# Attention phase: deeper softmax ring and transpose lag, a third score bank, and an output projection cut into smaller pieces over one PSUM bank

A Trainium2 kernel in raw Bass, reviewed for correctness before it was run.

## The reference

~~~python
import numpy as np
import jax
import jax.numpy as jnp
def _softmax(x, axis=-1):
    return jax.nn.softmax(x, axis=axis)
def _gelu(x):
    return jax.nn.gelu(x, approximate=True)
def _silu(x):
    return jax.nn.silu(x)
def _sigmoid(x):
    return jax.nn.sigmoid(x)
def _layernorm(x, axis=-1, eps=1e-05):
    m = jnp.mean(x, axis=axis, keepdims=True)
    v = jnp.var(x, axis=axis, keepdims=True)
    return (x - m) / jnp.sqrt(v + eps)
def _scatter_add(tgt, idx, src, axis=0):
    return tgt.at[idx].add(src)
def _segment_sum(src, seg, n):
    return jax.ops.segment_sum(src, seg, n)
kernel_name = 'mk_xattn_ffn_d1_seqx_r2_276421'
def setup_inputs(seed: int=0):
    np.random.seed(seed)
    _w = jnp.asarray
    def _rec_inputs():
        import jax
        import jax.numpy as jnp
        _rk = jax.random.key(seed)
        x = -0.0002928 + 1 * jax.random.normal(jax.random.fold_in(_rk, 1), (8, 1024, 512), jnp.float32)
        _lenS = 1024 - jax.random.randint(jax.random.fold_in(_rk, 7), (8,), 0, max(1, 1024 // 4) + 1, jnp.int32)
        _lenS2 = 1024 - jax.random.randint(jax.random.fold_in(_rk, 8), (8,), 0, max(1, 1024 // 4) + 1, jnp.int32)
        _ctx_1024P = jax.random.normal(jax.random.fold_in(_rk, 11), (8, 16, 512), jnp.float32)
        _ctx_1024c = jax.random.dirichlet(jax.random.fold_in(_rk, 511), 0.3 * jnp.ones((16,), jnp.float32), (8, 1024))
        _ctx_1024t = jnp.einsum('bsk,bkd->bsd', _ctx_1024c, _ctx_1024P)
        _ctx_1024t = _ctx_1024t * jax.lax.rsqrt(jnp.mean(jnp.square(_ctx_1024t)) + 1e-12) * 0.953939
        ctx_1024 = -1.39393e-06 + 0.999914 * (_ctx_1024t + 0.3 * jax.random.normal(jax.random.fold_in(_rk, 611), (8, 1024, 512), jnp.float32))
        return (x, ctx_1024)
    x, ctx_1024 = _rec_inputs()
    def _L0_xattn_setup():
        import jax, jax.numpy as jnp
        import numpy as np
        D_MODEL = 512
        N_HEADS = 16
        D_K = D_MODEL // N_HEADS
        WINDOW = 128
        NEG = -1000000000.0
        key = jax.random.key(seed)
        ks = jax.random.split(key, 11)
        B, S = (2, 1024)
        scale = 1.0 / np.sqrt(D_MODEL)
        inp = {'Q': jax.random.normal(ks[0], (B, S, D_MODEL), jnp.float32), 'K': jax.random.normal(ks[1], (B, S, D_MODEL), jnp.float32), 'V': jax.random.normal(ks[2], (B, S, D_MODEL), jnp.float32), 'Wq': jax.random.normal(ks[3], (D_MODEL, D_MODEL), jnp.float32) * scale, 'bq': jnp.zeros((D_MODEL,), jnp.float32), 'Wk': jax.random.normal(ks[4], (D_MODEL, D_MODEL), jnp.float32) * scale, 'bk': jnp.zeros((D_MODEL,), jnp.float32), 'Wv': jax.random.normal(ks[5], (D_MODEL, D_MODEL), jnp.float32) * scale, 'bv': jnp.zeros((D_MODEL,), jnp.float32), 'Wo': jax.random.normal(ks[6], (D_MODEL, D_MODEL), jnp.float32) * scale, 'bo': jnp.zeros((D_MODEL,), jnp.float32)}
        return inp
    _L0_xattn_all = _L0_xattn_setup()
    _L0_xattn_in = {k: v for k, v in _L0_xattn_all.items() if k in ('Wq', 'bq', 'Wk', 'bk', 'Wv', 'bv', 'Wo', 'bo')}
    del _L0_xattn_all
    def _L0_ffn_setup():
        import jax, jax.numpy as jnp
        import numpy as np
        DMODEL = 512
        N_EXPERTS = 16
        EXPERT_SIZE = 128
        K = 4
        key = jax.random.key(seed)
        k1, k2, k3, k4 = jax.random.split(key, 4)
        std_sel = 1.0 / np.sqrt(DMODEL)
        std_val = 1.0 / np.sqrt(N_EXPERTS * EXPERT_SIZE)
        return {'x': jax.random.normal(k1, (4, 1024, DMODEL), dtype=jnp.float32), 'expert_sel': jax.random.normal(k2, (N_EXPERTS, DMODEL), dtype=jnp.float32) * std_sel, 'keys': jax.random.normal(k3, (N_EXPERTS, DMODEL, EXPERT_SIZE), dtype=jnp.float32) * std_sel, 'values': jax.random.normal(k4, (N_EXPERTS, EXPERT_SIZE, DMODEL), dtype=jnp.float32) * std_val, 'route_scale': jnp.ones((1,), dtype=jnp.float32)}
    _L0_ffn_all = _L0_ffn_setup()
    _L0_ffn_in = {k: v for k, v in _L0_ffn_all.items() if k in ('expert_sel', 'keys', 'values', 'route_scale')}
    del _L0_ffn_all
    return {'x': x, 'ctx_1024': ctx_1024, 'L0_xattn_Wq': _L0_xattn_in['Wq'], 'L0_xattn_bq': _L0_xattn_in['bq'], 'L0_xattn_Wk': _L0_xattn_in['Wk'], 'L0_xattn_bk': _L0_xattn_in['bk'], 'L0_xattn_Wv': _L0_xattn_in['Wv'], 'L0_xattn_bv': _L0_xattn_in['bv'], 'L0_xattn_Wo': _L0_xattn_in['Wo'], 'L0_xattn_bo': _L0_xattn_in['bo'], 'L0_ffn_expert_sel': _L0_ffn_in['expert_sel'], 'L0_ffn_keys': _L0_ffn_in['keys'], 'L0_ffn_values': _L0_ffn_in['values'], 'L0_ffn_route_scale': _L0_ffn_in['route_scale']}
def reference(x, ctx_1024, L0_xattn_Wq, L0_xattn_bq, L0_xattn_Wk, L0_xattn_bk, L0_xattn_Wv, L0_xattn_bv, L0_xattn_Wo, L0_xattn_bo, L0_ffn_expert_sel, L0_ffn_keys, L0_ffn_values, L0_ffn_route_scale):
    import jax
    import jax.numpy as jnp
    def _L0_xattn_ref(Q, K, V, Wq, bq, Wk, bk, Wv, bv, Wo, bo):
        import jax, jax.numpy as jnp
        import numpy as np
        D_MODEL = 512
        N_HEADS = 16
        D_K = D_MODEL // N_HEADS
        WINDOW = 128
        NEG = -1000000000.0
        B, S, _ = Q.shape
        q = Q @ Wq + bq
        k = K @ Wk + bk
        v = V @ Wv + bv
        q = q.reshape(B, S, N_HEADS, D_K).transpose(0, 2, 1, 3)
        k = k.reshape(B, S, N_HEADS, D_K).transpose(0, 2, 1, 3)
        v = v.reshape(B, S, N_HEADS, D_K).transpose(0, 2, 1, 3)
        scores = jnp.einsum('bhqd,bhkd->bhqk', q, k) / jnp.sqrt(jnp.float32(D_K))
        rel = jnp.arange(S)[None, :] - jnp.arange(S)[:, None]
        win = (rel >= -WINDOW) & (rel <= WINDOW)
        scores = jnp.where(win[None, None], scores, NEG)
        probs = jax.nn.softmax(scores, axis=-1)
        out = jnp.einsum('bhqk,bhkd->bhqd', probs, v)
        out = out.transpose(0, 2, 1, 3).reshape(B, S, D_MODEL)
        return out @ Wo + bo
    def _L0_ffn_ref(x, expert_sel, keys, values, route_scale):
        import jax, jax.numpy as jnp
        import numpy as np
        DMODEL = 512
        N_EXPERTS = 16
        EXPERT_SIZE = 128
        K = 4
        sel_logits = jnp.einsum('btd,ed->bte', x, expert_sel)
        sel_probs = jax.nn.sigmoid(sel_logits)
        _, sel_index = jax.lax.top_k(sel_probs, K)
        sel_val = jnp.take_along_axis(sel_probs, sel_index, axis=-1)
        sel_val = sel_val / jnp.clip(sel_val.sum(-1, keepdims=True), 1e-09)
        sel_val = sel_val * route_scale
        scores_all = jax.nn.relu(jnp.einsum('btd,edh->bteh', x, keys))
        values_all = jnp.einsum('bteh,ehv->btev', scores_all, values)
        sel_idx_exp = sel_index[..., None]
        selected = jnp.take_along_axis(values_all, sel_idx_exp, axis=2)
        out = (selected * sel_val[..., None]).sum(axis=2)
        return out
    x = x + _L0_xattn_ref(_layernorm(x, axis=-1), ctx_1024, ctx_1024, L0_xattn_Wq, L0_xattn_bq, L0_xattn_Wk, L0_xattn_bk, L0_xattn_Wv, L0_xattn_bv, L0_xattn_Wo, L0_xattn_bo)
    x = x + _L0_ffn_ref(_layernorm(x, axis=-1), L0_ffn_expert_sel, L0_ffn_keys, L0_ffn_values, L0_ffn_route_scale)
    return x
_drawn_inputs = setup_inputs
def setup_inputs(seed=0):
    import zlib
    import numpy as np
    out = dict(_drawn_inputs(seed))
    spreads = {'L0_xattn_bq': (0.0, 0.361),
     'L0_xattn_bk': (0.0, 0.8),
     'L0_xattn_bv': (0.0, 0.1),
     'L0_xattn_bo': (0.0, 0.1)}
    factors = {}
    for name, (base, spread) in spreads.items():
        noise = np.random.default_rng([zlib.crc32(name.encode()), seed]).standard_normal(out[name].shape)
        drawn = base * np.exp(spread * noise) if base else spread * noise
        out[name] = jnp.asarray(drawn.astype(out[name].dtype))
    for name, factor in factors.items():
        out[name] = (out[name] * factor).astype(out[name].dtype)
    return out
~~~

## The kernel before

This version passed the check below.

Parts that the change does not touch are left out, as marked.

~~~python
from contextlib import ExitStack
import concourse.bass as bass
from concourse import mybir
ALU = mybir.AluOpType
ACT = mybir.ActivationFunctionType
F32 = mybir.dt.float32
F32R = mybir.dt.float32r
BF16 = mybir.dt.bfloat16
AX_X = mybir.AxisListType.X
P = 128
B, SEQ, D = 8, 1024, 512
HEADS, DK = 16, 32
C = D // P
NT = SEQ // P
HG = P // DK
TILES = C * NT
GROUP = NT * HG
UNITS = C * GROUP
HALF = SEQ // 2
NE, TOPK = 16, 4
BLK = 512
NB = B * SEQ // BLK
TB = BLK // P
EPS = 1e-5
SCALE = 1.0 / float(DK) ** 0.5
MASKED = -1e30
BIG = 3e38
CREDIT = 64
LAG = 6
RING = 8
NSM = 4
NQT = 4
NBANK = 8
NSTAGE = 4
PRODUCTS = ((0, 0), (0, 1), (1, 0))
LOAD_QK = 16 * 6
LOAD_IN = 16 * 2
class Steps:
    def __init__(self, items):
        self.items = items
        self.total = {}
        self.ordinal = {}
        self.seen = {}
        for it in items:
            self.seen[it] = dict(self.total)
            self.total[it[0]] = self.total.get(it[0], 0) + 1
            self.ordinal[it] = self.total[it[0]]
class Count:
    def __init__(self, steps, before):
        self.steps, self.before = steps, before
    def upto(self, item, back=0):
# ... lines 52 to 54 left out
def leave(job):
    out = [] if job[0] == "v" else [("round", *job)]
    return out + [("evac", *job)] + ([("store", *job)] if job[0] in ("qk", "v") else [])
def project_steps(par, prepare_next, load_next):
    jobs = [("qk", par, g, q) for g in range(C) for q in "qk"] + [("v", par, t) for t in range(TB)]
# ... lines 60 to 66 left out
    for n, job in enumerate(jobs):
        for it in at.pop(n, []) + [("job", *job)]:
            items.append(it)
            if it[0] == "job":
                for earlier in waiting:
                    items += leave(earlier)
                waiting = [it[1:]]
    assert not at
# ... lines 75 to 79 left out
        for what in ("tc", "tx"):
            items += [("job", what, 0, t)] + leave((what, 0, t))
    return Steps(items + [("settle",)])
def attention_steps(mine, after, ahead):
    at = {}
    def put(slot, *steps):
        at.setdefault(slot, []).extend(steps)
    def exists(n):
        return mine if n >= 0 else after
    if mine:
        if not after:
            put(-1, ("load_qk", 0), ("load_v", 0))
        for g in range(C if ahead else C - 1):
            put(g * GROUP, ("load_qk", g + 1))
            put(g * GROUP + 12, ("load_v", g + 1))
        put(UNITS - 36, ("o_move",))
    if after:
        put(0, ("load_res", 0), ("load_res", 1))
        put(5, ("res_bias", 0))
        put(9, ("res_bias", 1))
        for t in range(NT):
            s0 = 12 + 9 * t
            for third in range(3):
                put(s0 + third, ("out", t, third))
            put(s0 + 3, ("out_evac", t), ("store", t))
            if t + 2 < NT:
                put(s0 + 3, ("load_res", t + 2))
                put(s0 + 11, ("res_bias", t + 2))
    items = []
    for s in range(-1, UNITS):
        if s >= 0:
            if mine:
                items += [("score", s)]
            if s % 2 and exists(s - 3):
                items += [("invert", (s - 3) // 2), ("norm", s - 3), ("norm", s - 2)]
            if exists(s - LAG):
                items += [("turn", s - LAG)]
            u = s - LAG - 2
            if u % HG == HG - 1 and exists(u):
                tile = u // HG
                t = tile % NT
                items += [("pv", k) for k in ([tile - 1] if t else []) + ([tile] if t == NT - 1 else [])]
            u = s - LAG - 4
            if u % HG == HG - 1 and exists(u):
                g, t = divmod(u // HG, NT)
# ... lines 125 to 131 left out
ROUTE = ("logits", "logits_evac", "logits_turn", "sigmoid", "choose", "weigh", "gates_turn", "gates_evac")
# ... lines 133 to 155 left out
def build_kernel(nc, x, ctx_in, wq, bq, wk, bk, wv, bv, wo, bo, sel, keys, values, route_scale, out):
# ... lines 157 to 159 left out
    x2f = nc.dram_tensor("x2_scratch", (B * SEQ, D), F32, kind="Internal").ap()
    qk_scratch = {q: nc.dram_tensor(f"{q}_scratch", (2, D, B * SEQ), F32, kind="Internal").ap() for q in "qk"}
    v_scratch = nc.dram_tensor("v_scratch", (B * SEQ, D), F32, kind="Internal").ap()
    with ExitStack() as whole:
        def sem(name):
            return whole.enter_context(nc.semaphore(name))
        psum = [whole.enter_context(nc.psum_tensor(f"bank{i}", [P, 512], F32)) for i in range(8)]
# ... lines 167 to 182 left out
        job_full, job_hi, job_free = sem("job_full"), sem("job_hi"), sem("job_free")
        scores, masked, exped = sem("scores"), sem("masked"), sem("exped")
        inverted, normed = sem("inverted"), sem("normed")
        transposed, pt_by_act, pt_by_dve = sem("transposed"), sem("pt_by_act"), sem("pt_by_dve")
        pv_done, o_hi, o_free = sem("pv_done"), sem("o_hi"), sem("o_free")
        out_full, out_free, res_ready = sem("out_full"), sem("out_free"), sem("res_ready")
        stats3, rstd3, xn3 = sem("stats3"), sem("rstd3"), sem("xn3")
        turned2, x2t_hi, x2t_ready = sem("turned2"), sem("x2t_hi"), sem("x2t_ready")
# ... lines 191 to 207 left out
        credits = [stats_done, rstd_done, xn_ready, job_full, job_hi, job_free, *qk_stored, *v_stored,
                   scores, masked, exped, inverted, normed, transposed, pt_by_act, pt_by_dve, pv_done, o_hi,
                   o_free, out_full, out_free, res_ready, *stored, *out_stored,
                   stats3, rstd3, xn3, turned2, x2t_hi, x2t_ready, logits_done, logits_out, logits_tok,
                   router_exp, gates_ready, gates_turned, gates_out, gate_full, gate_ready, hidden_full,
# ... lines 213 to 217 left out
        ident = whole.enter_context(nc.sbuf_tensor("ident", [P, P], F32))
        ident_bf = whole.enter_context(nc.sbuf_tensor("ident_bf", [P, P], BF16))
        pick = whole.enter_context(nc.sbuf_tensor("pick", [P, NE], BF16))
        half_neg = whole.enter_context(nc.sbuf_tensor("half_neg", [P, 1], F32))
        scale_col = whole.enter_context(nc.sbuf_tensor("scale_col", [P, 1], F32))
        with ExitStack() as attention:
            wo_w = [attention.enter_context(nc.sbuf_tensor(f"wo_{n}", [P, C, D], F32R)) for n in ("hi", "lo")]
            bias_o = attention.enter_context(nc.sbuf_tensor("bias_o", [P, D], F32))
            window = attention.enter_context(nc.sbuf_tensor("window", [P, 3 * P], F32))
            with ExitStack() as phase1:
                def sb(name, shape, dt=F32):
                    return phase1.enter_context(nc.sbuf_tensor(name, shape, dt))
                w = {n: [sb(f"w{n}_{part}", [P, C, D], F32R) for part in ("hi", "lo")] for n in "qkv"}
                w["o"] = wo_w
                bias = {n: sb(f"bias_{n}", [P, C]) for n in "qk"}
                bias_v = sb("bias_v", [P, D])
                with nc.sbuf_tensor("w_raw", [P, 4, C, D], F32) as w_raw, nc.Block() as block:
# ... lines 235 to 257 left out
                    def _(pool):
# ... lines 259 to 262 left out
                        pool.memset(pick[:], 0.0).then_inc(pool_own, 1)
                        pool.memset(window[:], 0.0).then_inc(pool_own, 1)
                        pool.memset(half_neg[:], -0.5)
                        pool.wait_ge(pool_own, 4)
# ... lines 267 to 301 left out
                with nc.Block() as block:
                    @block.sync
                    def _(sp):
                        def walk(steps, n, b, is_first):
                            base = b * (2 * BLK) if isinstance(b, int) else sp.snap(b * (2 * BLK))
                            for it in steps.items:
                                kind, args = it[0], it[1:]
                                if kind == "load":
# ... lines 310 to 314 left out
                                    for dst, src in ((x_in, xf), (c_in, cf)):
                                        sp.dma_start(dst[par][:], src[bass.ds(at, BLK), :].rearrange(
                                            "(t p) d -> p t d", p=P)).then_inc(got_in[par], 16)
                                elif kind == "store" and args[0] == "qk":
                                    _, par, g, q = args
                                    _, slot = qk_slot(par, g, q)
                                    wait_alone(sp, job_free, n.upto(("evac", *args)))
                                    sp.dma_start(qk_scratch[q][:, g * P:g * P + P, bass.ds(base + par * BLK, BLK)
                                                               ].rearrange("a p n -> p a n"),
                                                 qk_stage[:, slot].bitcast(F32)).then_inc(qk_stored[slot], 16)
                                elif kind == "store":
                                    _, par, t = args
                                    wait_alone(sp, job_free, n.upto(("evac", *args)))
# ... lines 328 to 345 left out
                    def _(act):
                        def walk(steps, n, b, is_first):
                            for it in steps.items:
                                kind, args = it[0], it[1:]
                                if kind != "round":
                                    continue
                                bank = job_bank(n, args)
                                if args[0] == "qk":
                                    _, par, g, q = args
# ... lines 355 to 357 left out
                                    act.wait_ge(job_full, n.upto(("job", *args)))
                                    act.activation(qk_stage[:, slot, 0, :], bank[:], ACT.Identity,
                                                   bias=bias[q][:, g:g + 1]).then_inc(job_hi, 1)
                                else:
# ... lines 362 to 364 left out
                                    act.copy(dst[:, :, t * P:t * P + P],
                                             bank[:].rearrange("p (c n) -> p c n", c=C)).then_inc(job_hi, 1)
                        rounds1(act, walk)
                    @block.vector
                    def _(dve):
                        def walk(steps, n, b, is_first):
# ... lines 371 to 376 left out
                            for it in steps.items:
# ... lines 378 to 407 left out
                                elif kind == "evac":
                                    what, par, t = args
                                    hi, lo = (x_t if what == "tx" else c_t)[par]
                                    wait_alone(dve, job_hi, n.upto(("round", *args)))
                                    dve.tensor_tensor(lo[:, :, t * P:t * P + P],
                                                      job_bank(n, args)[:].rearrange("p (c n) -> p c n", c=C),
                                                      hi[:, :, t * P:t * P + P].bitcast(F32),
                                                      ALU.subtract).then_inc(job_free, 1)
                        rounds1(dve, walk)
                    @block.tensor
                    def _(pe):
                        def walk(steps, n, b, is_first):
                            for it in steps.items:
# ... lines 421 to 423 left out
                                if kind != "job":
                                    continue
                                bank = job_bank(n, args)
                                pe.wait_ge(job_free, n.before("evac") + (CREDIT + n.steps.ordinal[it] - NBANK))
                                if args[0] == "tx":
                                    _, par, t = args
                                    pe.wait_ge(xn_ready, n.upto(("ln_apply", par, t)))
                                    for c in range(C):
                                        last = pe.transpose(bank[:, c * P:c * P + P],
                                                            x_norm[:, t % 2, c * P:c * P + P], ident[:])
                                elif args[0] == "tc":
# ... lines 435 to 438 left out
                                    for c in range(C):
                                        last = pe.transpose(bank[:, c * P:c * P + P],
                                                            c_in[par][:, t, c * P:c * P + P], ident[:])
                                elif args[0] == "qk":
# ... lines 443 to 446 left out
                                    for m, (c, a, s) in enumerate([(c, a, s) for c in range(C) for a, s in PRODUCTS]):
                                        last = pe.matmul(bank[:], w[q][a][:, c, g * P:g * P + P], src[s][:, c, :],
                                                         start=(m == 0), stop=(m == 3 * C - 1))
                                else:
                                    _, par, t = args
                                    for m, (c, s, a) in enumerate([(c, s, a) for c in range(C) for s, a in PRODUCTS]):
                                        last = pe.matmul(bank[:], c_t[par][s][:, c, t * P:t * P + P],
                                                         w["v"][a][:, c, :], start=(m == 0), stop=(m == 3 * C - 1))
                                last.then_inc(job_full, 1)
                        rounds1(pe, walk)
            with ExitStack() as phase2:
                def sb(name, shape, dt=F32):
                    return phase2.enter_context(nc.sbuf_tensor(name, shape, dt))
                stack = {q: [sb(f"stack_{q}{i}", [P, HG, SEQ], F32R) for i in range(2)] for q in "qk"}
                v_group = [sb(f"v_group{i}", [P, NT, P]) for i in range(2)]
                neg_scores = sb("neg_scores", [P, NSM, 3 * P])
                neg_max, row_sum, row_inv = sb("neg_max", [P, RING]), sb("row_sum", [P, RING]), sb("row_inv", [P, RING])
                probs = sb("probs", [P, RING, 3 * P])
                probs_t = sb("probs_t", [P, NQT, HG, 3 * P])
                o_t = [sb(f"o_t_{n}", [P, C, SEQ], F32R) for n in ("hi", "lo")]
                o_new = [sb(f"o_new_{n}", [P, 2, SEQ], F32R) for n in ("hi", "lo")]
                res = sb("res", [P, 2, D])
                score_bank, turn_bank, o_bank, out_bank = psum[0:2], psum[2:4], psum[4:6], psum[6:8]
                def rounds2(eng, walk):
                    walk(attention_steps(True, False, True), 0)
                    with eng.Fori(1, B - 1) as b:
                        walk(attention_steps(True, True, True), b)
                    walk(attention_steps(True, True, False), B - 1)
                    walk(attention_steps(False, True, False), B)
                def done(b, per_batch, number):
                    return b * per_batch + (CREDIT + number + 1)
                def keys_of(t):
                    return (P if t == 0 else 0), (2 * P if t == NT - 1 else 3 * P)
                def unit(u):
                    tile, h = divmod(u, HG)
                    g, t = divmod(tile, NT)
                    return g, t, h
                def move_turned(eng, u, b):
                    g, t, h = unit(u)
                    lo, hi = keys_of(t)
                    wait_alone(eng, pv_done, done(b, TILES, u // HG - NQT + 1))
                    wait_alone(eng, transposed, done(b, UNITS, u))
                    dst = probs_t[:, t % NQT, h, lo:hi]
                    if u % 2 == 0:
                        eng.copy(dst, turn_bank[0][:, lo:hi]).then_inc(pt_by_act, 1)
                    else:
                        eng.tensor_copy(dst, turn_bank[1][:, lo:hi]).then_inc(pt_by_dve, 1)
                def o_place(part, g, half):
                    g %= C
                    cols = slice(half * HALF, half * HALF + HALF)
                    return o_new[part][:, g, cols] if g < 2 else o_t[part][:, g, cols]
                with nc.Block() as block:
                    @block.sync
                    def _(sp):
                        def walk(items, b):
                            here = b * SEQ if isinstance(b, int) else sp.snap(b * SEQ)
                            for it in items:
                                kind, args = it[0], it[1:]
                                if kind == "load_qk":
                                    g = args[0]
                                    token = here + SEQ * (g // C)
                                    wait_alone(sp, scores, done(b, UNITS, (g - 1) * GROUP - 1))
                                    f0 = g % C * P
                                    for q, parts_of in (("q", (0, 0, 1)), ("k", (0, 1, 0))):
# ... lines 511 to 515 left out
                                elif kind == "load_v":
                                    g = args[0]
                                    token = here + SEQ * (g // C)
                                    wait_alone(sp, pv_done, done(b, TILES, (g - 1) * NT - 1))
                                    f0 = g % C * P
                                    sp.dma_start(v_group[g % 2][:], v_scratch[bass.ds(token, SEQ), f0:f0 + P
                                                                              ].rearrange("(t p) d -> p t d", p=P)
                                                 ).then_inc(got_v[g % 2], 16)
                                elif kind == "o_move":
                                    wait_alone(sp, o_free, done(b, 2 * C, 3))
                                    wait_alone(sp, out_full, done(b, NT, -1))
                                    for part in range(2):
                                        sp.dma_start(o_t[part][:, 0:2, :].bitcast(F32),
                                                     o_new[part][:].bitcast(F32)).then_inc(o_moved, 16)
                                elif kind == "load_res":
                                    t = args[0]
                                    wait_alone(sp, stored[t % 2], b * (8 * NT) + (CREDIT + 16 * (t // 2) - 8 * NT))
                                    sp.dma_start(res[:, t % 2, :], xf[bass.ds(here + (t * P - SEQ), P), :]
                                                 ).then_inc(got_res[t % 2], 16)
                                elif kind == "store":
                                    t = args[0]
                                    wait_alone(sp, out_free, done(b, NT, t - NT))
                                    sp.dma_start(x2f[bass.ds(here + (t * P - SEQ), P), :],
                                                 res[:, t % 2, :]).then_inc(stored[t % 2], 16)
                        rounds2(sp, walk)
                        for s in stored:
                            sp.wait_ge(s, CREDIT + 8 * NT * B)
                    @block.gpsimd
                    def _(pool):
                        def walk(items, b):
                            for it in items:
                                kind, args = it[0], it[1:]
                                if kind == "norm":
                                    u = args[0]
                                    g, t, h = unit(u)
                                    lo, hi = keys_of(t)
                                    p = probs[:, u % RING, lo:hi]
                                    wait_alone(pool, inverted, done(b, UNITS // 2, u // 2))
                                    pool.tensor_scalar(p, p, row_inv[:, u % RING:u % RING + 1], 1.0,
                                                       ALU.mult, ALU.mult).then_inc(normed, 1)
                                elif kind == "res_bias":
                                    t = args[0]
                                    wait_alone(pool, got_res[t % 2], b * (8 * NT) + (16 * (t // 2 + 1) - 8 * NT))
                                    pool.tensor_tensor(res[:, t % 2, :], res[:, t % 2, :], bias_o[:],
                                                       ALU.add).then_inc(res_ready, 1)
                        rounds2(pool, walk)
                    @block.scalar
                    def _(act):
                        def walk(items, b):
                            for it in items:
                                kind, args = it[0], it[1:]
                                if kind == "score":
                                    u = args[0]
                                    g, t, h = unit(u)
                                    lo, hi = keys_of(t)
                                    act.wait_ge(transposed, done(b, UNITS, u - RING))
                                    act.wait_ge(masked, done(b, UNITS, u))
                                    act.activation(probs[:, u % RING, lo:hi], neg_scores[:, u % NSM, lo:hi], ACT.Exp,
                                                   bias=neg_max[:, u % RING:u % RING + 1], scale=-1.0,
                                                   accum_out=row_sum[:, u % RING:u % RING + 1]).then_inc(exped, 1)
                                elif kind == "turn" and args[0] % 2 == 0:
                                    move_turned(act, args[0], b)
                                elif kind == "o_evac":
                                    g, half = args
                                    if g not in (0, 1):
                                        act.wait_ge(out_full, done(b, NT, -1 if g > 0 else -1 - NT))
                                    elif not (isinstance(b, int) and b == 0):
                                        act.wait_ge(o_moved, b * 32)
                                    act.wait_ge(pv_done, done(b, TILES, g * NT + (NT // 2 if half == 0 else NT - 1)))
                                    act.copy(o_place(0, g, half), o_bank[half][:]).then_inc(o_hi, 1)
                        rounds2(act, walk)
                    @block.vector
                    def _(dve):
                        def walk(items, b):
                            for it in items:
                                kind, args = it[0], it[1:]
                                if kind == "score":
                                    u = args[0]
                                    g, t, h = unit(u)
                                    lo, hi = keys_of(t)
                                    wait_alone(dve, exped, done(b, UNITS, u - NSM))
                                    wait_alone(dve, scores, done(b, UNITS, u))
                                    dve.tensor_tensor_reduce(out=neg_scores[:, u % NSM, lo:hi],
                                                             in0=score_bank[u % 2][:, lo:hi], in1=window[:, lo:hi],
                                                             scale=-SCALE, scalar=BIG, op0=ALU.add, op1=ALU.min,
                                                             accum_out=neg_max[:, u % RING:u % RING + 1]
                                                             ).then_inc(masked, 1)
                                elif kind == "invert":
                                    u = 2 * args[0]
                                    wait_alone(dve, normed, done(b, UNITS, u + 1 - RING))
                                    wait_alone(dve, exped, done(b, UNITS, u + 1))
                                    dve.reciprocal(row_inv[:, u % RING:u % RING + 2],
                                                   row_sum[:, u % RING:u % RING + 2]).then_inc(inverted, 1)
                                elif kind == "turn" and args[0] % 2 == 1:
                                    move_turned(dve, args[0], b)
                                elif kind == "o_evac":
                                    g, half = args
                                    wait_alone(dve, o_hi, done(b, 2 * C, 2 * g + half))
                                    dve.tensor_tensor(o_place(1, g, half), o_bank[half][:],
                                                      o_place(0, g, half).bitcast(F32),
                                                      ALU.subtract).then_inc(o_free, 1)
                                elif kind == "out_evac":
                                    t = args[0]
                                    wait_alone(dve, res_ready, done(b, NT, t - NT))
                                    wait_alone(dve, out_full, done(b, NT, t - NT))
                                    dve.tensor_tensor(res[:, t % 2, :], out_bank[t % 2][:], res[:, t % 2, :],
                                                      ALU.add).then_inc(out_free, 1)
                        rounds2(dve, walk)
                    @block.tensor
                    def _(pe):
                        def walk(items, b):
                            for it in items:
                                kind, args = it[0], it[1:]
                                if kind == "score":
                                    u = args[0]
                                    g, t, h = unit(u)
                                    lo, hi = keys_of(t)
                                    if u % GROUP == 0:
                                        pe.wait_ge(got_qk[g % 2], b * (LOAD_QK * C // 2) + LOAD_QK * (g // 2 + 1))
                                    pe.wait_ge(masked, done(b, UNITS, u - 2))
                                    pe.matmul(score_bank[u % 2][:, lo:hi],
                                              stack["q"][g % 2][0:3 * DK, h, t * P:t * P + P],
                                              stack["k"][g % 2][0:3 * DK, h, (t - 1) * P + lo:(t - 1) * P + hi],
                                              start=True, stop=True).then_inc(scores, 1)
                                elif kind == "turn":
                                    u = args[0]
                                    g, t, h = unit(u)
                                    lo, hi = keys_of(t)
                                    moved = pt_by_act if u % 2 == 0 else pt_by_dve
                                    pe.wait_ge(moved, done(b, UNITS // 2, u // 2 - 1))
                                    pe.wait_ge(normed, done(b, UNITS, u))
                                    for col in range(lo, hi, P):
                                        last = pe.transpose(turn_bank[u % 2][:, col:col + P],
                                                            probs[:, u % RING, col:col + P], ident[:])
                                    last.then_inc(transposed, 1)
                                elif kind == "pv":
                                    g, k = divmod(args[0], NT)
                                    last_tile = g * NT + min(k + 1, NT - 1)
                                    for moved in (pt_by_act, pt_by_dve):
                                        pe.wait_ge(moved, done(b, UNITS // 2, (last_tile + 1) * HG // 2 - 1))
                                    if k == 0 or k == NT // 2 - 1:
                                        half = 0 if k == 0 else 1
                                        pe.wait_ge(o_free, done(b, 2 * C, 2 * g - 2 + half))
                                    if k == 0:
                                        pe.wait_ge(got_v[g % 2], b * (16 * C // 2) + 16 * (g // 2 + 1))
                                    for half in range(2):
                                        q0 = max(k - 1, half * NT // 2)
                                        q1 = min(k + 2, (half + 1) * NT // 2)
                                        if q0 >= q1:
                                            continue
                                        begins = k == 0 or (half == 1 and k == NT // 2 - 1)
                                        for h in range(HG):
                                            pieces = probs_t[:, q0 % NQT:q0 % NQT + q1 - q0, h, :]
                                            first_col = (k - q0 + 1) * P
                                            moving = diagonal(pieces, first_col, q1 - q0)
                                            col = (q0 * P) % HALF
                                            out_cols = o_bank[half][DK * h:DK * h + DK, col:col + (q1 - q0) * P]
                                            last = pe.matmul(out_cols.rearrange("p (q n) -> p q n", n=P),
                                                             v_group[g % 2][:, k, h * DK:(h + 1) * DK], moving,
                                                             start=begins, stop=True, skip_group_check=True)
                                    last.then_inc(pv_done, 1)
                                elif kind == "out":
                                    t, c_third = args
                                    bank = out_bank[t % 2]
                                    if c_third == 0:
                                        pe.wait_ge(o_moved, b * 32)
                                        pe.wait_ge(o_free, done(b, 2 * C, t // (NT // 2) - 2))
                                        pe.wait_ge(out_free, done(b, NT, t - NT - 2))
                                    products = [(c, a, v) for c in range(C) for a, v in PRODUCTS]
                                    for m in range(c_third * C, c_third * C + C):
                                        c, a, v = products[m]
                                        last = pe.matmul(bank[:], o_t[a][:, c, t * P:t * P + P], wo_w[v][:, c, :],
                                                         start=(m == 0), stop=(m == 3 * C - 1))
                                    if c_third == 2:
                                        last.then_inc(out_full, 1)
                        def diagonal(pieces, first_col, count):
                            ap = pieces[:, :, first_col:first_col + P]
                            if count == 1:
                                return ap
                            steps_ = [list(d) for d in ap.ap]
                            steps_[1][0] -= P
                            return bass.AP(tensor=ap.tensor, offset=ap.offset, ap=steps_)
                        rounds2(pe, walk)
        with ExitStack() as phase3:
            def sb(name, shape, dt=F32):
                return phase3.enter_context(nc.sbuf_tensor(name, shape, dt))
            keys_w = [sb(f"keys_{n}", [P, NE, C, P], F32R) for n in ("hi", "lo")]
            values_w = [sb(f"values_{n}", [P, NE, D], F32R) for n in ("hi", "lo")]
            sel_w = [sb(f"sel_{n}", [P, C, P], F32R) for n in ("hi", "lo")]
            with nc.sbuf_tensor("w_stage", [P, 2, 2048], F32) as w_stage, \
                    nc.sbuf_tensor("sel_raw", [NE, D], F32) as sel_raw:
# ... lines 707 to 713 left out
                with nc.Block() as block:
# ... lines 715 to 734 left out
                    def _(dve):
# ... lines 736 to 738 left out
                        dve.wait_ge(sel_turned, 1)
                        turned = psum[0][:, 0:C * NE].rearrange("p (c e) -> p c e", c=C)
                        dve.tensor_copy(sel_w[0][:, :, 0:NE], turned).then_inc(sel_split, 1)
                        dve.wait_ge(sel_split, 3)
# ... lines 743 to 749 left out
                    def _(pe):
                        pe.wait_ge(got_weight, 80)
                        for c in range(C):
                            last = pe.transpose(psum[0][:, c * NE:c * NE + NE], sel_raw[:, c * P:c * P + P],
                                                ident[0:NE, 0:NE])
                        last.then_inc(sel_turned, 1)
            x2 = [sb(f"x2_{par}", [P, TB, D]) for par in range(2)]
            x2_norm = sb("x2_norm", [P, 2, D])
            st2, mv2, rs2 = sb("st2", [P, 2, 6]), sb("mv2", [P, 2, 2]), sb("rs2", [P, 2, 1])
            x2_t = [[sb(f"x2_t{par}_{n}", [P, C, BLK], F32R) for n in ("hi", "lo")] for par in range(2)]
            gated_f = sb("gated_f", [P, 2, BLK])
            gated_w = [sb(f"gated_{n}", [P, 2, BLK], F32R) for n in ("hi", "lo")]
            gate_sb = sb("gate_sb", [P, 2, BLK])
            gates_t = [sb(f"gates_t{par}", [P, BLK], BF16) for par in range(2)]
# ... lines 764 to 770 left out
            parts = sb("parts", [P, TB, 3 * NE], BF16)
            out_bank, hidden_bank, gate_bank, misc_bank = psum[0:4], psum[4:6], psum[6], psum[7]
            ROUTE_OWN = 12 + TB * 3
            first3 = first_block_steps()
# ... lines 775 to 987 left out
INPUTS = ["x", "ctx_1024", "L0_xattn_Wq", "L0_xattn_bq", "L0_xattn_Wk", "L0_xattn_bk", "L0_xattn_Wv", "L0_xattn_bv",
          "L0_xattn_Wo", "L0_xattn_bo", "L0_ffn_expert_sel", "L0_ffn_keys", "L0_ffn_values", "L0_ffn_route_scale"]
def kernel(**inputs):
# ... lines 991 to 995 left out
    for name in INPUTS:
        a = np.ascontiguousarray(inputs[name])
        arrays[name + "_dram"] = a
        args.append(nc.dram_tensor(name + "_dram", a.shape, mybir.dt.from_np(a.dtype), kind="ExternalInput").ap())
    args.append(nc.dram_tensor("out_dram", (B, SEQ, D), F32, kind="ExternalOutput").ap())
# ... lines 1001 to 1004 left out
~~~

## The change

The change aims to keep the tensor engine from stalling in the attention phase. Scores rotate over three PSUM banks instead of two. The ring of probabilities grows to 16 units, and transposes trail the scores by 8 units, so softmax has more slack. To free a bank, the output projection uses a single bank and is issued as six pieces of two matmuls, spread over the previous batch's tail and most of the current batch. The waits that protect the `o_t` columns are split by half to match the new timetable.

~~~diff
--- before.py
+++ after.py
@@ -25,15 +25,17 @@
 SCALE = 1.0 / float(DK) ** 0.5
 MASKED = -1e30
 BIG = 3e38
 CREDIT = 64
-LAG = 6
-RING = 8
+LAG = 8
+RING = 16
 NSM = 4
+NSCORE = 3
 NQT = 4
 NBANK = 8
 NSTAGE = 4
 PRODUCTS = ((0, 0), (0, 1), (1, 0))
+OUT_PIECES = 6
 LOAD_QK = 16 * 6
 LOAD_IN = 16 * 2
 class Steps:
     def __init__(self, items):
@@ -91,21 +93,21 @@
             put(-1, ("load_qk", 0), ("load_v", 0))
         for g in range(C if ahead else C - 1):
             put(g * GROUP, ("load_qk", g + 1))
             put(g * GROUP + 12, ("load_v", g + 1))
-        put(UNITS - 36, ("o_move",))
+        put(UNITS - 26, ("o_move",))
     if after:
         put(0, ("load_res", 0), ("load_res", 1))
         put(5, ("res_bias", 0))
         put(9, ("res_bias", 1))
         for t in range(NT):
-            s0 = 12 + 9 * t
-            for third in range(3):
-                put(s0 + third, ("out", t, third))
-            put(s0 + 3, ("out_evac", t), ("store", t))
+            s0 = 6 + 2 * OUT_PIECES * t
+            for piece in range(OUT_PIECES):
+                put(s0 + 2 * piece, ("out", t, piece))
+            put(s0 + 2 * OUT_PIECES, ("out_evac", t), ("store", t))
             if t + 2 < NT:
-                put(s0 + 3, ("load_res", t + 2))
-                put(s0 + 11, ("res_bias", t + 2))
+                put(s0 + 2 * OUT_PIECES, ("load_res", t + 2))
+                put(s0 + 2 * OUT_PIECES + 8, ("res_bias", t + 2))
     items = []
     for s in range(-1, UNITS):
         if s >= 0:
             if mine:
@@ -465,9 +467,9 @@
                 probs_t = sb("probs_t", [P, NQT, HG, 3 * P])
                 o_t = [sb(f"o_t_{n}", [P, C, SEQ], F32R) for n in ("hi", "lo")]
                 o_new = [sb(f"o_new_{n}", [P, 2, SEQ], F32R) for n in ("hi", "lo")]
                 res = sb("res", [P, 2, D])
-                score_bank, turn_bank, o_bank, out_bank = psum[0:2], psum[2:4], psum[4:6], psum[6:8]
+                score_bank, turn_bank, o_bank, out_bank = psum[0:NSCORE], psum[3:5], psum[5:7], psum[7]
                 def rounds2(eng, walk):
                     walk(attention_steps(True, False, True), 0)
                     with eng.Fori(1, B - 1) as b:
                         walk(attention_steps(True, True, True), b)
@@ -577,9 +579,10 @@
                                     move_turned(act, args[0], b)
                                 elif kind == "o_evac":
                                     g, half = args
                                     if g not in (0, 1):
-                                        act.wait_ge(out_full, done(b, NT, -1 if g > 0 else -1 - NT))
+                                        act.wait_ge(out_full, done(b, NT, (half - 1) * (NT // 2) - 1 - (
+                                            0 if g > 0 else NT)))
                                     elif not (isinstance(b, int) and b == 0):
                                         act.wait_ge(o_moved, b * 32)
                                     act.wait_ge(pv_done, done(b, TILES, g * NT + (NT // 2 if half == 0 else NT - 1)))
                                     act.copy(o_place(0, g, half), o_bank[half][:]).then_inc(o_hi, 1)
@@ -595,9 +598,9 @@
                                     lo, hi = keys_of(t)
                                     wait_alone(dve, exped, done(b, UNITS, u - NSM))
                                     wait_alone(dve, scores, done(b, UNITS, u))
                                     dve.tensor_tensor_reduce(out=neg_scores[:, u % NSM, lo:hi],
-                                                             in0=score_bank[u % 2][:, lo:hi], in1=window[:, lo:hi],
+                                                             in0=score_bank[u % NSCORE][:, lo:hi], in1=window[:, lo:hi],
                                                              scale=-SCALE, scalar=BIG, op0=ALU.add, op1=ALU.min,
                                                              accum_out=neg_max[:, u % RING:u % RING + 1]
                                                              ).then_inc(masked, 1)
                                 elif kind == "invert":
@@ -617,9 +620,9 @@
                                 elif kind == "out_evac":
                                     t = args[0]
                                     wait_alone(dve, res_ready, done(b, NT, t - NT))
                                     wait_alone(dve, out_full, done(b, NT, t - NT))
-                                    dve.tensor_tensor(res[:, t % 2, :], out_bank[t % 2][:], res[:, t % 2, :],
+                                    dve.tensor_tensor(res[:, t % 2, :], out_bank[:], res[:, t % 2, :],
                                                       ALU.add).then_inc(out_free, 1)
                         rounds2(dve, walk)
                     @block.tensor
                     def _(pe):
@@ -631,10 +634,12 @@
                                     g, t, h = unit(u)
                                     lo, hi = keys_of(t)
                                     if u % GROUP == 0:
                                         pe.wait_ge(got_qk[g % 2], b * (LOAD_QK * C // 2) + LOAD_QK * (g // 2 + 1))
-                                    pe.wait_ge(masked, done(b, UNITS, u - 2))
-                                    pe.matmul(score_bank[u % 2][:, lo:hi],
+                                    earlier = u - NSCORE if u >= NSCORE else (u - UNITS) + (
+                                        UNITS - 1 - u) // NSCORE * NSCORE
+                                    pe.wait_ge(masked, done(b, UNITS, earlier))
+                                    pe.matmul(score_bank[u % NSCORE][:, lo:hi],
                                               stack["q"][g % 2][0:3 * DK, h, t * P:t * P + P],
                                               stack["k"][g % 2][0:3 * DK, h, (t - 1) * P + lo:(t - 1) * P + hi],
                                               start=True, stop=True).then_inc(scores, 1)
                                 elif kind == "turn":
@@ -674,20 +679,21 @@
                                                              v_group[g % 2][:, k, h * DK:(h + 1) * DK], moving,
                                                              start=begins, stop=True, skip_group_check=True)
                                     last.then_inc(pv_done, 1)
                                 elif kind == "out":
-                                    t, c_third = args
-                                    bank = out_bank[t % 2]
-                                    if c_third == 0:
+                                    t, piece = args
+                                    bank = out_bank
+                                    if piece == 0:
                                         pe.wait_ge(o_moved, b * 32)
                                         pe.wait_ge(o_free, done(b, 2 * C, t // (NT // 2) - 2))
-                                        pe.wait_ge(out_free, done(b, NT, t - NT - 2))
+                                        pe.wait_ge(out_free, done(b, NT, t - NT - 1))
                                     products = [(c, a, v) for c in range(C) for a, v in PRODUCTS]
-                                    for m in range(c_third * C, c_third * C + C):
+                                    per_piece = 3 * C // OUT_PIECES
+                                    for m in range(piece * per_piece, (piece + 1) * per_piece):
                                         c, a, v = products[m]
                                         last = pe.matmul(bank[:], o_t[a][:, c, t * P:t * P + P], wo_w[v][:, c, :],
                                                          start=(m == 0), stop=(m == 3 * C - 1))
-                                    if c_third == 2:
+                                    if piece == OUT_PIECES - 1:
                                         last.then_inc(out_full, 1)
                         def diagonal(pieces, first_col, count):
                             ap = pieces[:, :, first_col:first_col + P]
                             if count == 1:
~~~

## The check

The check is the build for the chip, then a run in the instruction-level simulator with its race detector on. The run must end, and the outputs must be finite and agree with the reference within bounds. The ways it can end:

A. it passes
B. a data race: two accesses to the same memory (SBUF, PSUM or DRAM) that nothing orders, a PSUM bank conflict among them
C. a semaphore race: a wait that different increments can meet, or an increment or clear that is not ordered with a wait and can change what the wait sees
D. deadlock or hang: instructions wait on each other for ever, whether the build finds the cycle, the simulator stops, or the run times out
E. NaN or inf turns up in an output or on the way
F. wrong values: finite, but they differ from the reference by more than the check allows
G. a read of memory that was never written or still holds another tile's data, or an access out of bounds
H. the build refuses the kernel: no space, an operand or instruction that the hardware rules do not allow, or a check of the builder such as low-precision accumulation
I. the chip stops the program with an error

## The review, before the run

Steps are counted as `s` within one walk. UNITS=128, GROUP=32, LAG=8.

**Score banks (highest risk).** 128 is not a multiple of 3, so a plain `u - NSCORE` would name the wrong bank owner at a batch boundary. The `earlier` expression handles the first three units:
- u=0 gives -128+126=-2, which is unit 126, bank 0.
- u=1 gives -127+126=-1, which is unit 127, bank 1.
- u=2 gives -126+123=-3, which is unit 125, bank 2.

Each is the last earlier user of that bank. DVE increments `masked` in unit order, so the PE write follows the read. In batch 0 the thresholds are 62 to 64, met by the 64 credits. DVE reads `score_bank[u % NSCORE]` after `scores` for the same u.

**Ring of 16.** 128 % 16 = 0, so negative units map correctly (-8 and 120 both give slot 8).
- `probs` and `row_sum`: ACT waits `transposed` of u-16. That implies normed and inverted for that unit.
- `row_inv`: DVE waits `normed` of u+1-16.
- `neg_max`: the wait on `exped` of u-4 covers it.
- The lowest batch-0 thresholds are near 49, positive and covered by credits.

**probs_t.** Tile T moves from step 4T+8 and waits for pv T-3, which PE issues at 4T+5. Both moved by the same lag. Slot reuse still waits for the last of the three readers.

**o_bank.** pv k=0 of group g is at 32g+17. The evacuations of group g-1 are at 32g+3 and, for the second half, 32g+11. The second half begins at k=3 under its own `o_free` wait.

**Output projection.** Tile t runs at slots 6+12t to 16+12t and is evacuated at 18+12t.
- The last piece is at 100 and the last evacuation at 102, so no slot is left over.
- 12 products over 6 pieces are 2 each; start and stop still fall on m=0 and m=11.
- Tile t+1 starts in the slot where tile t is evacuated. PE waits `done(b, NT, t - NT - 1)`, the previous evacuation. DVE needs only the score of that step, already issued by PE, so there is no cycle.
- `res_bias(t)` for t≥2 lands 16 slots before its `out_evac`.

**o_t reuse.** `o_evac(2, 0)` falls at s=99, before the last projection piece at 100. Waiting there for all eight tiles would deadlock. The new wait gives -5 for half 0, which is tile 3 at slot 52, and only tiles 0..3 read columns 0..511. Half 1 at s=107 waits for tile 7. For g=-1 the offsets -13 and -9 name the same tiles one batch earlier. Columns still being read by tiles 4..7 are disjoint.

**o_move.** At slot 102 it waits for `out_full` of tile 7 (PE slot 100) and `o_free` number 3 (s=75). ACT and PE wait `o_moved` at `b * 32`, which matches two DMAs of 16 per walk.

**Least trusted place.** The first projection piece at slot 6 waits `o_free` number -2, the first half of group 3. The lines that place `o_evac` are not shown. The `pv_done` wait on k=4 points to t=5, hence s=3, which is safe. t=4 would have deadlocked before the change. t=6 would put it at s=7, after slot 6, and would deadlock now.

**Space.** Phase 2 sums to about 203,200 bytes per partition, including `wo_w`, the biases and the identities. The Trainium skill page on SBUF gives about 208 KiB usable (212,992 bytes). The visible phase 3 tensors already exceed 206,000 bytes and built. PSUM is 3+2+2+1 = 8 banks.

**DMA semaphores.** On `stored`, `got_res` and `got_v`, each later DMA is still issued only after the earlier one was waited for, and on `got_qk` each later `load_qk` step only after the earlier step's total on that semaphore was waited for.

**Numerics.** The same products are added in the same order, so values do not change.

Chances: A 90%, B 3%, C 1%, D 3%, E 0.5%, F 1%, G 0.5%, H 1%, I 0%.
Forecast: A.

## The result

The version passed the check.

## Which parts matter

Each of these was run through the same check:

- the change without its part at lines 101 to 469 (from `s0 = 12 + 9 * t`) of the kernel before: was refused by the build ("IndexError: list index out of range /   line 590, in build_kernel: @block.vector /   line 626, in _: rounds2(dve, walk)")
- the change without its part at lines 581 to 599 (from `act.wait_ge(out_full, done(b, NT, -1 if g > 0 else -1 - NT))`) of the kernel before: failed with a data race ("PsumBankConflict: PSUM bank conflict (core 0): PE WRITE(bank0) and the earlier DVE READ(bank0) both use PSUM bank 0, partitions 0-31, and nothing orders them: the earlier instruction is DVE instruction #585 and engine PE is only synchronized with DVE instructions through #582. Two engines may not access one 2048-byte PSUM bank within the same 32-partition quadrant at the same time, reads included and whether or not their bytes overlap (here partitions 0-127 on DVE and 0-127 on PE): the bank is one single-ported RAM per partition and the hardware does not")
- the change without its part at lines 621 to 636 (from `dve.tensor_tensor(res[:, t % 2, :], out_bank[t % 2][:], res[:, t % 2, `) of the kernel before: was refused by the build ("AssertionError: tensor_tensor partition size mismatch: AP[0] has 128 partitions, AP[1] has 512 partitions /   line 590, in build_kernel: @block.vector /   line 626, in _: rounds2(dve, walk)")

## Why

The version holds because every PSUM bank whose owner rule changed had its writer, its reader and its wait changed together. The line ranges in the three part-runs are those of the kernel before.

**Score banks.** PE writes `score_bank[u % NSCORE]` and DVE reads `score_bank[u % NSCORE]` after `wait_alone(dve, scores, done(b, UNITS, u))`. PE may reuse a bank only after `pe.wait_ge(masked, done(b, UNITS, earlier))`.

Inside a batch `earlier` is `u - 3`. Since 128 % 3 = 2, the boundary needs its own formula, which gives -2, -1 and -3 for units 0, 1 and 2. These are units 126, 127 and 125, the last users of banks 0, 1 and 2.

A plain `u - NSCORE` would wait on unit 125 for unit 0, while unit 126 is the last reader of bank 0. It would also wait on 126 for unit 1, while 127 is the last reader of bank 1. That slip was not run.

The run without lines 581 to 599 shows what a mismatch does. It restores both the old ACT wait and DVE's `score_bank[u % 2]`, and it ended in a `PsumBankConflict` between a PE write and a DVE read of bank 0. The code holds such pairs. Under `u % 2` unit 2 is read from bank 0, while PE's unit 3 writes bank 0 after waiting only for unit 0. The message names DVE instructions #582 and #585 but no units, so the pair it caught need not be this one.

**The list of banks.** Without lines 101 to 469, `score_bank` stays `psum[0:2]`, and the vector block ends in `IndexError`. Index 2 is first asked for at unit 2. The third part-run keeps `out_bank[t % 2][:]` although `out_bank` is now one tensor. The index then picks a row, and the build reports 128 partitions against 512.

**One projection bank.** Tile t+1 starts at slot 18 + 12t, the slot that also evacuates tile t. PE waits `done(b, NT, t - NT - 1)`, which is 64 + 8(b-1) + t, so t evacuations of this walk. The old `t - NT - 2` would let PE write the bank before DVE had read it (not run). Six pieces of two products are the twelve products, so `start` and `stop` still fall on the first and last.

**`o_t` columns.** `o_evac(2, 0)` comes at step 99 if it sits at t=5, a placement inferred because that line is left out. The new wait is -5, which counts to tile 3 of this walk, done at slot 52. Only tiles 0 to 3 read columns 0 to 511. Half 1 waits for tile 7, done at slot 100.

**Start of the projection.** Its first piece, at slot 6, waits for the first-half `o_free` of group 3, which comes at step 3 by the same inferred placement. If that evacuation sat at step 7, PE's wait at slot 6 would precede PE's score 7, and DVE's score 7 would precede the evacuation. PE would wait for DVE, and DVE for PE (not run).

**Ring.** 128 % 16 = 0, so slots agree across batches. ACT rewrites a slot only after `transposed` of `u - RING`.

**Not settled.** No run isolates `RING`, `LAG`, the `earlier` formula, the `t - NT - 1` wait, the split wait or the `o_move` slot. The first part-run also restores the old projection timetable, but the build stops first. The second restores two lines at once, and the bank conflict says nothing about the split wait. The third also restores PE's old score lines, but the build stops first.

## On a chip

The pass says nothing of speed, so whether PE stalls less is open; no timing is shown. The Trainium skill page on PSUM says a bank conflict on trn2 ends the run with an error status and can give wrong data, so the waits on `masked` and `out_free` must hold for real engine timing as well; that they do rests on the code and the simulator's race detector, and no chip run is shown.

## The review in hindsight

The forecast was right. The deciding steps were working out `earlier` for units 0, 1 and 2 against 128 % 3, and counting `t - NT - 1` as the previous evacuation. The first part-run fits the bank split the review assumed, and the second shows the kind of conflict that the score-bank check was meant to rule out.

There is one real flaw of reasoning. On the split wait it says "Waiting there for all eight tiles would deadlock." It took for granted that a wait at step 99 on PE work at slot 100 blocks PE. The code shows otherwise. PE's score 100 waits for `masked` of unit 97, and DVE has already masked unit 99 before it reaches `o_evac` in step 99.

PE's turn at step 100 is unit 92. It needs ACT's move of unit 90, made at step 98, and the norm of unit 92, issued at step 95. PE can therefore reach the last piece, and by this count the old wait costs a stall and no hang (not run). The remark that t=4 "would have deadlocked before the change" fails on the same kind of count. Neither claim carried the forecast.

The t=6 case is different and does close a cycle, because PE itself stops at slot 6.

## What to carry to other kernels

When the number of rotating PSUM banks changes, change the writer's index, the reader's index and the reuse wait together; a reader left on the old modulus ended here in a PSUM bank conflict. When the count does not divide the trip length, work out the last owner of each bank across the loop boundary by hand. The Trainium skill page on PSUM treats the bank and 32-partition quadrant as the unit of conflict, so order the accesses by bank and not by bytes.
